# Weight loads split into small pieces and paced by the embedding gathers on the SP queue

A Trainium2 kernel in raw Bass, reviewed for correctness before it was run.

## The reference

~~~python
import numpy as np
import jax
import jax.numpy as jnp
def _softmax(x, axis=-1):
    return jax.nn.softmax(x, axis=axis)
def _gelu(x):
    return jax.nn.gelu(x, approximate=True)
def _silu(x):
    return jax.nn.silu(x)
def _sigmoid(x):
    return jax.nn.sigmoid(x)
def _layernorm(x, axis=-1, eps=1e-05):
    m = jnp.mean(x, axis=axis, keepdims=True)
    v = jnp.var(x, axis=axis, keepdims=True)
    return (x - m) / jnp.sqrt(v + eps)
def _scatter_add(tgt, idx, src, axis=0):
    return tgt.at[idx].add(src)
def _segment_sum(src, seg, n):
    return jax.ops.segment_sum(src, seg, n)
kernel_name = 'mk_dlrm_tower_d1_rec_r8_2ba5e7'
def setup_inputs(seed: int=0):
    np.random.seed(seed)
    _w = jnp.asarray
    def _rec_inputs():
        import jax
        import jax.numpy as jnp
        _tk = jax.random.key(seed)
        dense_ctx = jax.random.normal(jax.random.fold_in(_tk, 190), (512, 16), jnp.float32)
        ids = jnp.stack([jax.random.randint(jax.random.fold_in(_tk, 200 + f), (512,), 0, v, jnp.int32) for f, v in enumerate([1000, 125000, 1000, 125000, 12500, 1000, 125000, 12500, 1250, 12500, 125000, 125000, 12500, 125000, 1000, 12500, 1250, 12500, 1250, 125000, 1250, 125000, 125000, 12500, 125000, 1250, 1000, 12500, 125000, 1250, 125000, 12500, 1250, 1250, 1250, 1000, 1000, 1000, 125000])], axis=1)
        tbl_0 = 0.05 * jax.random.normal(jax.random.fold_in(_tk, 500 + 0), (1000, 16), jnp.float32)
        tbl_1 = 0.05 * jax.random.normal(jax.random.fold_in(_tk, 500 + 1), (125000, 16), jnp.float32)
        tbl_2 = 0.05 * jax.random.normal(jax.random.fold_in(_tk, 500 + 2), (1000, 16), jnp.float32)
        tbl_3 = 0.05 * jax.random.normal(jax.random.fold_in(_tk, 500 + 3), (125000, 16), jnp.float32)
        tbl_4 = 0.05 * jax.random.normal(jax.random.fold_in(_tk, 500 + 4), (12500, 16), jnp.float32)
        tbl_5 = 0.05 * jax.random.normal(jax.random.fold_in(_tk, 500 + 5), (1000, 16), jnp.float32)
        tbl_6 = 0.05 * jax.random.normal(jax.random.fold_in(_tk, 500 + 6), (125000, 16), jnp.float32)
        tbl_7 = 0.05 * jax.random.normal(jax.random.fold_in(_tk, 500 + 7), (12500, 16), jnp.float32)
        tbl_8 = 0.05 * jax.random.normal(jax.random.fold_in(_tk, 500 + 8), (1250, 16), jnp.float32)
        tbl_9 = 0.05 * jax.random.normal(jax.random.fold_in(_tk, 500 + 9), (12500, 16), jnp.float32)
        tbl_10 = 0.05 * jax.random.normal(jax.random.fold_in(_tk, 500 + 10), (125000, 16), jnp.float32)
        tbl_11 = 0.05 * jax.random.normal(jax.random.fold_in(_tk, 500 + 11), (125000, 16), jnp.float32)
        tbl_12 = 0.05 * jax.random.normal(jax.random.fold_in(_tk, 500 + 12), (12500, 16), jnp.float32)
        tbl_13 = 0.05 * jax.random.normal(jax.random.fold_in(_tk, 500 + 13), (125000, 16), jnp.float32)
        tbl_14 = 0.05 * jax.random.normal(jax.random.fold_in(_tk, 500 + 14), (1000, 16), jnp.float32)
        tbl_15 = 0.05 * jax.random.normal(jax.random.fold_in(_tk, 500 + 15), (12500, 16), jnp.float32)
        tbl_16 = 0.05 * jax.random.normal(jax.random.fold_in(_tk, 500 + 16), (1250, 16), jnp.float32)
        tbl_17 = 0.05 * jax.random.normal(jax.random.fold_in(_tk, 500 + 17), (12500, 16), jnp.float32)
        tbl_18 = 0.05 * jax.random.normal(jax.random.fold_in(_tk, 500 + 18), (1250, 16), jnp.float32)
        tbl_19 = 0.05 * jax.random.normal(jax.random.fold_in(_tk, 500 + 19), (125000, 16), jnp.float32)
        tbl_20 = 0.05 * jax.random.normal(jax.random.fold_in(_tk, 500 + 20), (1250, 16), jnp.float32)
        tbl_21 = 0.05 * jax.random.normal(jax.random.fold_in(_tk, 500 + 21), (125000, 16), jnp.float32)
        tbl_22 = 0.05 * jax.random.normal(jax.random.fold_in(_tk, 500 + 22), (125000, 16), jnp.float32)
        tbl_23 = 0.05 * jax.random.normal(jax.random.fold_in(_tk, 500 + 23), (12500, 16), jnp.float32)
        tbl_24 = 0.05 * jax.random.normal(jax.random.fold_in(_tk, 500 + 24), (125000, 16), jnp.float32)
        tbl_25 = 0.05 * jax.random.normal(jax.random.fold_in(_tk, 500 + 25), (1250, 16), jnp.float32)
        tbl_26 = 0.05 * jax.random.normal(jax.random.fold_in(_tk, 500 + 26), (1000, 16), jnp.float32)
        tbl_27 = 0.05 * jax.random.normal(jax.random.fold_in(_tk, 500 + 27), (12500, 16), jnp.float32)
        tbl_28 = 0.05 * jax.random.normal(jax.random.fold_in(_tk, 500 + 28), (125000, 16), jnp.float32)
        tbl_29 = 0.05 * jax.random.normal(jax.random.fold_in(_tk, 500 + 29), (1250, 16), jnp.float32)
        tbl_30 = 0.05 * jax.random.normal(jax.random.fold_in(_tk, 500 + 30), (125000, 16), jnp.float32)
        tbl_31 = 0.05 * jax.random.normal(jax.random.fold_in(_tk, 500 + 31), (12500, 16), jnp.float32)
        tbl_32 = 0.05 * jax.random.normal(jax.random.fold_in(_tk, 500 + 32), (1250, 16), jnp.float32)
        tbl_33 = 0.05 * jax.random.normal(jax.random.fold_in(_tk, 500 + 33), (1250, 16), jnp.float32)
        tbl_34 = 0.05 * jax.random.normal(jax.random.fold_in(_tk, 500 + 34), (1250, 16), jnp.float32)
        tbl_35 = 0.05 * jax.random.normal(jax.random.fold_in(_tk, 500 + 35), (1000, 16), jnp.float32)
        tbl_36 = 0.05 * jax.random.normal(jax.random.fold_in(_tk, 500 + 36), (1000, 16), jnp.float32)
        tbl_37 = 0.05 * jax.random.normal(jax.random.fold_in(_tk, 500 + 37), (1000, 16), jnp.float32)
        tbl_38 = 0.05 * jax.random.normal(jax.random.fold_in(_tk, 500 + 38), (125000, 16), jnp.float32)
        _rk = jax.random.fold_in(_tk, 7)
        W_top1 = 0.0606339 * jax.random.normal(jax.random.fold_in(_tk, 801), (272, 512), jnp.float32)
        W_top2 = 0.0441942 * jax.random.normal(jax.random.fold_in(_tk, 802), (512, 256), jnp.float32)
        W_top3 = 0.0625 * jax.random.normal(jax.random.fold_in(_tk, 803), (256, 1), jnp.float32)
        b_top1 = jnp.zeros((512,), jnp.float32)
        b_top2 = jnp.zeros((256,), jnp.float32)
        return (dense_ctx, ids, tbl_0, tbl_1, tbl_2, tbl_3, tbl_4, tbl_5, tbl_6, tbl_7, tbl_8, tbl_9, tbl_10, tbl_11, tbl_12, tbl_13, tbl_14, tbl_15, tbl_16, tbl_17, tbl_18, tbl_19, tbl_20, tbl_21, tbl_22, tbl_23, tbl_24, tbl_25, tbl_26, tbl_27, tbl_28, tbl_29, tbl_30, tbl_31, tbl_32, tbl_33, tbl_34, tbl_35, tbl_36, tbl_37, tbl_38, W_top1, b_top1, W_top2, b_top2, W_top3)
    dense_ctx, ids, tbl_0, tbl_1, tbl_2, tbl_3, tbl_4, tbl_5, tbl_6, tbl_7, tbl_8, tbl_9, tbl_10, tbl_11, tbl_12, tbl_13, tbl_14, tbl_15, tbl_16, tbl_17, tbl_18, tbl_19, tbl_20, tbl_21, tbl_22, tbl_23, tbl_24, tbl_25, tbl_26, tbl_27, tbl_28, tbl_29, tbl_30, tbl_31, tbl_32, tbl_33, tbl_34, tbl_35, tbl_36, tbl_37, tbl_38, W_top1, b_top1, W_top2, b_top2, W_top3 = _rec_inputs()
    def _L0_rec_setup():
        import jax, jax.numpy as jnp
        import numpy as np
        key = jax.random.key(seed)
        k1, k2, k3 = jax.random.split(key, 3)
        B, M, D = (512, 39, 16)
        H = [128, 128]
        x = jax.random.normal(k1, (B, M, D), dtype=jnp.float32)
        W0 = jax.random.normal(k2, (1, M * M, H[0]), dtype=jnp.float32) * 0.05
        W1 = jax.random.normal(k3, (1, M * H[0], H[1]), dtype=jnp.float32) * 0.05
        return {'x': x, 'W0': W0, 'W1': W1}
    _L0_rec_all = _L0_rec_setup()
    _L0_rec_in = {k: v for k, v in _L0_rec_all.items() if k in ('W0', 'W1')}
    del _L0_rec_all
    return {'dense_ctx': dense_ctx, 'ids': ids, 'tbl_0': tbl_0, 'tbl_1': tbl_1, 'tbl_2': tbl_2, 'tbl_3': tbl_3, 'tbl_4': tbl_4, 'tbl_5': tbl_5, 'tbl_6': tbl_6, 'tbl_7': tbl_7, 'tbl_8': tbl_8, 'tbl_9': tbl_9, 'tbl_10': tbl_10, 'tbl_11': tbl_11, 'tbl_12': tbl_12, 'tbl_13': tbl_13, 'tbl_14': tbl_14, 'tbl_15': tbl_15, 'tbl_16': tbl_16, 'tbl_17': tbl_17, 'tbl_18': tbl_18, 'tbl_19': tbl_19, 'tbl_20': tbl_20, 'tbl_21': tbl_21, 'tbl_22': tbl_22, 'tbl_23': tbl_23, 'tbl_24': tbl_24, 'tbl_25': tbl_25, 'tbl_26': tbl_26, 'tbl_27': tbl_27, 'tbl_28': tbl_28, 'tbl_29': tbl_29, 'tbl_30': tbl_30, 'tbl_31': tbl_31, 'tbl_32': tbl_32, 'tbl_33': tbl_33, 'tbl_34': tbl_34, 'tbl_35': tbl_35, 'tbl_36': tbl_36, 'tbl_37': tbl_37, 'tbl_38': tbl_38, 'W_top1': W_top1, 'b_top1': b_top1, 'W_top2': W_top2, 'b_top2': b_top2, 'W_top3': W_top3, 'L0_rec_W0': _L0_rec_in['W0'], 'L0_rec_W1': _L0_rec_in['W1']}
def reference(dense_ctx, ids, tbl_0, tbl_1, tbl_2, tbl_3, tbl_4, tbl_5, tbl_6, tbl_7, tbl_8, tbl_9, tbl_10, tbl_11, tbl_12, tbl_13, tbl_14, tbl_15, tbl_16, tbl_17, tbl_18, tbl_19, tbl_20, tbl_21, tbl_22, tbl_23, tbl_24, tbl_25, tbl_26, tbl_27, tbl_28, tbl_29, tbl_30, tbl_31, tbl_32, tbl_33, tbl_34, tbl_35, tbl_36, tbl_37, tbl_38, W_top1, b_top1, W_top2, b_top2, W_top3, L0_rec_W0, L0_rec_W1):
    import jax
    import jax.numpy as jnp
    def _L0_rec_ref(x, W0, W1):
        import jax, jax.numpy as jnp
        import numpy as np
        m = x.shape[1]
        x0 = x
        xk = x
        outs = []
        for W in (W0, W1):
            Hk = xk.shape[1]
            Hn = W.shape[-1]
            Wr = W.reshape(m, Hk, Hn)
            xk = jnp.einsum('bid,bjd,ijh->bhd', x0, xk, Wr)
            outs.append(xk)
        result = jnp.concatenate(outs, axis=1)
        return jnp.sum(result, axis=-1)
    e = jnp.stack([tbl_0[ids[:, 0]], tbl_1[ids[:, 1]], tbl_2[ids[:, 2]], tbl_3[ids[:, 3]], tbl_4[ids[:, 4]], tbl_5[ids[:, 5]], tbl_6[ids[:, 6]], tbl_7[ids[:, 7]], tbl_8[ids[:, 8]], tbl_9[ids[:, 9]], tbl_10[ids[:, 10]], tbl_11[ids[:, 11]], tbl_12[ids[:, 12]], tbl_13[ids[:, 13]], tbl_14[ids[:, 14]], tbl_15[ids[:, 15]], tbl_16[ids[:, 16]], tbl_17[ids[:, 17]], tbl_18[ids[:, 18]], tbl_19[ids[:, 19]], tbl_20[ids[:, 20]], tbl_21[ids[:, 21]], tbl_22[ids[:, 22]], tbl_23[ids[:, 23]], tbl_24[ids[:, 24]], tbl_25[ids[:, 25]], tbl_26[ids[:, 26]], tbl_27[ids[:, 27]], tbl_28[ids[:, 28]], tbl_29[ids[:, 29]], tbl_30[ids[:, 30]], tbl_31[ids[:, 31]], tbl_32[ids[:, 32]], tbl_33[ids[:, 33]], tbl_34[ids[:, 34]], tbl_35[ids[:, 35]], tbl_36[ids[:, 36]], tbl_37[ids[:, 37]], tbl_38[ids[:, 38]]], axis=1)
    z = _L0_rec_ref(e, L0_rec_W0, L0_rec_W1)
    z = z.reshape(z.shape[0], -1)
    h = jnp.concatenate([z, dense_ctx], axis=1)
    h = jnp.maximum(h @ W_top1 + b_top1, 0.0)
    h = jnp.maximum(h @ W_top2 + b_top2, 0.0)
    y = h @ W_top3
    return y
_drawn_inputs = setup_inputs
def setup_inputs(seed=0):
    import zlib
    import numpy as np
    out = dict(_drawn_inputs(seed))
    spreads = {'b_top1': (0.0, 0.1), 'b_top2': (0.0, 0.1)}
    factors = {'tbl_0': 4.759,
     'tbl_1': 5.236,
     'tbl_2': 4.703,
     'tbl_3': 4.99,
     'tbl_4': 5.267,
     'tbl_5': 5.099,
     'tbl_6': 4.796,
     'tbl_7': 5.309,
     'tbl_8': 5.497,
     'tbl_9': 4.533,
     'tbl_10': 5.277,
     'tbl_11': 4.873,
     'tbl_12': 4.748,
     'tbl_13': 4.472,
     'tbl_14': 4.839,
     'tbl_15': 4.943,
     'tbl_16': 5.23,
     'tbl_17': 4.85,
     'tbl_18': 5.307,
     'tbl_19': 5.683,
     'tbl_20': 4.85,
     'tbl_21': 5.357,
     'tbl_22': 4.916,
     'tbl_23': 5.132,
     'tbl_24': 4.661,
     'tbl_25': 5.12,
     'tbl_26': 5.058,
     'tbl_27': 5.118,
     'tbl_28': 4.963,
     'tbl_29': 4.933,
     'tbl_30': 5.044,
     'tbl_31': 4.516,
     'tbl_32': 4.983,
     'tbl_33': 4.996,
     'tbl_34': 4.891,
     'tbl_35': 5.225,
     'tbl_36': 4.714,
     'tbl_37': 5.379,
     'tbl_38': 5.062,
     'L0_rec_W1': 5.304}
    for name, (base, spread) in spreads.items():
        noise = np.random.default_rng([zlib.crc32(name.encode()), seed]).standard_normal(out[name].shape)
        drawn = base * np.exp(spread * noise) if base else spread * noise
        out[name] = jnp.asarray(drawn.astype(out[name].dtype))
    for name, factor in factors.items():
        out[name] = (out[name] * factor).astype(out[name].dtype)
    return out
~~~

## The kernel before

This version passed the check below.

~~~python
from contextlib import ExitStack
import numpy as np
import concourse.bass as bass
from concourse import mybir
ALU = mybir.AluOpType
ACT = mybir.ActivationFunctionType
F32 = mybir.dt.float32
F32R = mybir.dt.float32r
BF16 = mybir.dt.bfloat16
I32 = mybir.dt.int32
U32 = mybir.dt.uint32
P = 128
FIELDS = 39
DIM = 16
BATCH = 512
BLOCK = 32
QUARTER = 10
BLOCKS = BATCH // BLOCK
GROUP = 128
GROUPS = BATCH // GROUP
COLS = BLOCK * DIM
SUB = P // DIM
SUBS = BLOCK // SUB
WIDE = FIELDS + 1
TILES = 6
LEFT = FIELDS * (FIELDS + 1) // 2 - TILES * P
QUAD = 32
H1, H2 = 512, 256
def first_of_pair():
    return [p % FIELDS for p in range(P)]
def pair_tiles():
    first = first_of_pair()
    room = {i: TILES * first.count(i) for i in range(FIELDS)}
    partners = {i: [i] if i >= LEFT else [] for i in range(FIELDS)}
    need = {i: room[i] - len(partners[i]) for i in range(FIELDS)}
    open_fields = list(range(FIELDS))
    while open_fields:
        open_fields.sort(key=lambda i: (need[i], i))
        v = open_fields.pop(0)
        wins = need[v]
        for n, w in enumerate(open_fields):
            if n < wins:
                partners[v].append(w)
            else:
                partners[w].append(v)
                need[w] -= 1
        assert 0 <= wins <= len(open_fields)
    assert all(len(partners[i]) == room[i] for i in range(FIELDS))
    tiles = []
    for _ in range(TILES):
        tiles.append([partners[i].pop() for i in first])
    return tiles
def part_row(field, part):
    return QUAD * (field // QUARTER) + part * QUARTER + field % QUARTER
def selections():
    sel = np.zeros((P, TILES + 1, P), np.float32)
    back = np.zeros((P, WIDE), np.float32)
    tiles = [first_of_pair(), *pair_tiles()]
    for n, fields in enumerate(tiles):
        for p, i in enumerate(fields):
            for part in range(3):
                sel[part_row(i, part), n, p] = 1
    for i in range(FIELDS):
        for part in range(3):
            back[part_row(i, part), i] = 1
    return sel, back
def pair_rows():
    first, none = first_of_pair(), FIELDS * FIELDS
    ij = np.full((TILES + 1, P), none)
    ji = np.full((TILES + 1, P), none)
    for t, second in enumerate(pair_tiles()):
        for p, (i, j) in enumerate(zip(first, second)):
            ij[t, p] = i * FIELDS + j
            if i != j:
                ji[t, p] = j * FIELDS + i
    for n in range(3):
        for i in range(LEFT):
            ij[TILES, FIELDS * n + i] = i * FIELDS + i
    return ij, ji
NMLP = 4
STEPS = TILES + 1
TENSOR = dict(first=-3.51, second=(-3.43, -3.32, -3.09, -2.19, -1.71, -0.56),
              tile=(-0.0, 1.0, 2.0, 3.0, 4.0, 6.0), sum_squares=5.68, columns=-0.86, x1=8.68,
              dot=(10.74, 10.9, 11.77, 12.05))
SCALAR = dict(first=-2.73, high=(-1.73, -1.71, -0.8, -0.66, 4.2, 4.84), squares=2.8, sums=6.9, columns=0.41,
              x1=10.57, dot=(12.12, 12.27, 13.05, 13.06))
VECTOR = dict(product=(-4.16, -4.1, -3.16, -1.71, -1.14, -0.22), low=(-2.36, -1.86, -1.18, -0.66, 2.03, 3.28),
              squares=2.5, split=(-6.51, -6.31, -5.53, -5.32, -5.15), columns=0.72, x1=8.88)
GROUP_TENSOR = (dict(layer2=6.22, rate=2.58, tower=(23.18, 26.7, 31.41)),
                dict(layer2=6.11, rate=2.84, tower=(24.45, 27.61, 30.02)),
                dict(layer2=6.49, rate=2.72, tower=(22.71, 30.79, 31.9)))
GROUP_SCALAR = ((23.33, 26.23, 29.15, 32.32), (22.1, 26.57, 28.3, 32.76), (21.63, 26.88, 32.35, 75.59))
GROUP_VECTOR = (23.59, 23.68, 25.09)
def orders(tensor=TENSOR, scalar=SCALAR, vector=VECTOR, group_tensor=GROUP_TENSOR, group_scalar=GROUP_SCALAR,
           group_vector=GROUP_VECTOR):
    pe, act, dve = [], [], []
    for k in range(BLOCKS):
        for items, table in ((pe, tensor), (act, scalar), (dve, vector)):
            for name, steps in table.items():
                if isinstance(steps, float):
                    items.append((STEPS * k + steps, (name, k)))
                else:
                    items.extend((STEPS * k + step, (name, k, n)) for n, step in enumerate(steps))
    for g in range(GROUPS - 1):
        end = STEPS * (GROUP // BLOCK) * (g + 1)
        when = group_tensor[g]
        pe.extend((end + when["layer2"] + i / when["rate"], ("layer2", g, i)) for i in range(FIELDS))
        pe.extend((end + step, ("tower", g, n + 1)) for n, step in enumerate(when["tower"]))
        act.extend((end + step, ("tower", g, n)) for n, step in enumerate(group_scalar[g]))
        dve.append((end + group_vector[g], ("h1", g)))
    return [[what for _, what in sorted(items, key=lambda x: x[0])] for items in (pe, act, dve)]
def build(nc, table, ids, w0_ij, w0_ji, w1, sel, back, ident, dense, wt1, bt1, wt2, bt2, wt3, out):
    ctx = ExitStack()
    with ctx:
        def sb(name, shape, dt=F32):
            return ctx.enter_context(nc.sbuf_tensor(name, shape, dt))
        def bank(name, shape=(P, COLS), dt=F32):
            return ctx.enter_context(nc.psum_tensor(name, list(shape), dt))
        def sem(name):
            return ctx.enter_context(nc.semaphore(name))
        NPROD, NPART, NGATHER, NTURN = 5, 7, 3, 3
        pe_order, act_order, dve_order = orders()
        ids_sb = sb("ids_sb", [P, BLOCKS + 1, QUARTER], I32)
        rows = sb("rows", [P, BLOCKS, QUARTER], I32)
        gathered = sb("gathered", [P, NGATHER, QUARTER, DIM])
        rest = sb("rest", [P, QUARTER, DIM])
        parts = sb("parts", [P, 2, DIM // 2, QUAD, 2], BF16)
        turned = sb("turned", [P, NTURN, COLS], BF16)
        sel_f = sb("sel_f", [P, TILES + 1, P])
        sel_sb = sb("sel_sb", [P, TILES + 1, P], BF16)
        back_f = sb("back_f", [P, WIDE])
        back_sb = sb("back_sb", [P, WIDE], BF16)
        ident_f = sb("ident_f", [P, P])
        w0a = sb("w0a", [P, TILES + 1, P])
        w0b = sb("w0b", [P, TILES + 1, P])
        w0_hi = sb("w0_hi", [P, TILES + 1, P], F32R)
        w0_lo = sb("w0_lo", [P, TILES, P], F32R)
        first = sb("first", [P, 2, COLS])
        prod = sb("prod", [P, NPROD, COLS])
        prod_hi = sb("prod_hi", [P, NPART, COLS], F32R)
        prod_lo = sb("prod_lo", [P, NPART, COLS], F32R)
        square = sb("square", [P, 2, COLS])
        square_parts = sb("square_parts", [P, 2, COLS], F32R)
        x1 = sb("x1", [P, COLS])
        turned_hi = sb("turned_hi", [P, 2, SUBS, P], F32R)
        turned_lo = sb("turned_lo", [P, 2, SUBS, P], F32R)
        columns = sb("columns", [P, 2, SUBS, 2, WIDE], F32R)
        diag = sb("diag", [P, 2, SUBS, 2, SUB * WIDE], F32R)
        dots = sb("dots", [P, 2, WIDE, GROUP])
        w1_sb = sb("w1_sb", [P, FIELDS, P])
        dense_sb = sb("dense_sb", [P, GROUPS, DIM])
        dense_t = sb("dense_t", [DIM, BATCH])
        wt1_sb = sb("wt1_sb", [P, 2, H1])
        wtd_sb = sb("wtd_sb", [DIM, H1])
        wt2_sb = sb("wt2_sb", [P, H1 // P, H2])
        wt3_sb = sb("wt3_sb", [P, H2 // P])
        bt1_sb = sb("bt1_sb", [P, H1 // P])
        bt2_sb = sb("bt2_sb", [P, H2 // P])
        z2 = sb("z2", [P, GROUP])
        h1_dense = sb("h1_dense", [P, H1 // P, GROUP * (GROUPS - 1)])
        h1 = sb("h1", [P, H1 // P, GROUP])
        h2 = sb("h2", [P, H2 // P, GROUP])
        y = sb("y", [1, BATCH])
        copies = [bank(f"copies{i}") for i in range(3)]
        sums = [bank(f"sums{i}") for i in range(2)]
        ring = [bank(f"ring{i}") for i in range(2)]
        tower = bank("tower")
        dense_banks = [*sums, tower, sums[0]]
        h1_banks = [*copies, sums[0]]
        h2_banks = [sums[1], ring[0]]
        y_bank = ring[1]
        ids_in = sem("ids_in")
        sel_in = sem("sel_in")
        w0_in = sem("w0_in")
        w1_in = sem("w1_in")
        dense_in = sem("dense_in")
        tower_in = sem("tower_in")
        block_in = [sem(f"block_in{i}") for i in range(NGATHER)]
        diag_in = [sem(f"diag_in{i}") for i in range(2)]
        stored = sem("stored")
        ready = sem("ready")
        missing = sem("missing")
        zeroed = sem("zeroed")
        rows_ready = sem("rows_ready")
        dense_full = sem("dense_full")
        dense_stored = sem("dense_stored")
        rest_step = sem("rest_step")
        parts_ready = sem("parts_ready")
        turned_ready = sem("turned_ready")
        copied = sem("copied")
        first_ready = sem("first_ready")
        prod_ready = sem("prod_ready")
        hi_ready = sem("hi_ready")
        lo_ready = sem("lo_ready")
        tile_used = sem("tile_used")
        squared = sem("squared")
        square_hi = sem("square_hi")
        square_ready = sem("square_ready")
        square_used = sem("square_used")
        sums_stored = sem("sums_stored")
        ring_full = sem("ring_full")
        ring_drained = sem("ring_drained")
        ring_low = sem("ring_low")
        tower_full = sem("tower_full")
        tower_drained = sem("tower_drained")
        h1_summed = sem("h1_summed")
        last_h1_full = sem("last_h1_full")
        last_h1 = sem("last_h1")
        last_h2_full = sem("last_h2_full")
        last_h2 = [sem(f"last_h2_{n}") for n in range(H2 // P)]
        last_y_full = sem("last_y_full")
        last_y = sem("last_y")
        copy_order = [x for x in pe_order if x[0] in ("first", "second")]
        copy_no = {what: n for n, what in enumerate(copy_order)}
        ring_order = [("dense", 0)] + [x for x in pe_order if x[0] in ("columns", "x1", "dot")]
        ring_no = {what: n for n, what in enumerate(ring_order)}
        low_no = {what: n for n, what in enumerate(x for x in ring_order if x[0] in ("columns", "x1"))}
        def by_sub(of):
            return of[:, 0:SUBS * WIDE].rearrange("p (s i) -> p s i", i=WIDE)
        block = ctx.enter_context(nc.Block())
        @block.sync
        def _(sp):
            sp.dma_start(ids_sb[:], ids).then_inc(ids_in, 16)
            sp.dma_start(sel_f[:], sel).then_inc(sel_in, 16)
            sp.dma_start(back_f[:], back).then_inc(sel_in, 16)
            sp.dma_start(ident_f[:], ident).then_inc(sel_in, 16)
            sp.dma_start(w0a[:], w0_ij).then_inc(w0_in, 16)
            sp.dma_start(w0b[:], w0_ji).then_inc(w0_in, 16)
            sp.dma_start(dense_sb[:], dense.rearrange("(g b) d -> b g d", b=GROUP)).then_inc(dense_in, 16)
            sp.dma_start(wtd_sb[:], wt1[2 * P:2 * P + DIM, :]).then_inc(dense_in, 16)
            sp.dma_start(bt1_sb[:], bt1).then_inc(dense_in, 16)
            def load_weights(k):
                if k == 0:
                    sp.dma_start(wt1_sb[:], wt1[0:2 * P, :].rearrange("(k p) n -> p k n", p=P)).then_inc(tower_in, 16)
                if k == 1:
                    half = FIELDS // 2
                    by_field = w1.rearrange("(i j) h -> j i h", i=FIELDS)
                    sp.dma_start(w1_sb[:, 0:half, :], by_field[:, 0:half, :]).then_inc(w1_in, 16)
                    sp.dma_start(w1_sb[:, half:FIELDS, :], by_field[:, half:FIELDS, :]).then_inc(w1_in, 16)
                if k == 2:
                    sp.dma_start(wt2_sb[:], wt2.rearrange("(k p) n -> p k n", p=P)).then_inc(tower_in, 16)
                    sp.dma_start(wt3_sb[:], wt3).then_inc(tower_in, 16)
                    sp.dma_start(bt2_sb[:], bt2).then_inc(tower_in, 16)
            sp.wait_ge(zeroed, 3)
            for k in range(BLOCKS):
                sp.wait_ge(ring_low, low_no["columns", k] + 1)
                if k >= 2:
                    sp.wait_ge(ring_full, ring_no["dot", k - 2, SUBS - 1] + 1)
                for b in range(SUB):
                    sp.dma_start(diag[DIM * b:DIM * b + DIM, k % 2, :, :, WIDE * b:WIDE * b + WIDE].bitcast(F32),
                                 columns[DIM * b:DIM * b + DIM, k % 2, :, :, :].bitcast(F32))\
                        .then_inc(diag_in[k % 2], 16)
                load_weights(k)
            sp.wait_ge(last_y, 1)
            sp.dma_start(out.rearrange("b o -> o b"), y[:]).then_inc(stored, 16)
            sp.wait_ge(stored, 16)
        @block.gpsimd
        def _(pool):
            pool.memset(gathered[3 * QUAD:P, :, QUARTER - 1, :], 0.0).then_inc(missing, 1)
            pool.wait_ge(rows_ready, 1)
            for k in range(BLOCKS):
                if k >= NGATHER:
                    pool.wait_ge(parts_ready, k - NGATHER + 1)
                for q in range(QUARTER):
                    if k >= 2 and q % 2 == 0:
                        pool.wait_ge(prod_ready, TILES * (k - 2) + q // 2 + 1)
                    n = P if 3 * QUARTER + q < FIELDS else 3 * QUAD
                    pool.indirect_dma_start(
                        gathered[0:n, k % NGATHER, q, :], None, table,
                        bass.IndirectOffsetOnAxis(ap=rows[0:n, k, q:q + 1], axis=0)).then_inc(block_in[k % NGATHER], 16)
        @block.vector
        def _(dve):
            dve.wait_ge(ids_in, 16)
            nc.vector.tensor_tensor(rows[:], ids_sb[:, 0:BLOCKS, :],
                                    ids_sb[:, BLOCKS:BLOCKS + 1, :].broadcast_to([P, BLOCKS, QUARTER]),
                                    ALU.add).then_inc(rows_ready, 1)
            nc.vector.memset(parts[:, :, :, 3 * QUARTER:QUAD, :], 0.0).then_inc(ready, 1)
            dve.wait_ge(sel_in, 48)
            nc.vector.tensor_copy(sel_sb[:], sel_f[:]).then_inc(ready, 1)
            nc.vector.tensor_copy(back_sb[:], back_f[:]).then_inc(ready, 1)
            dve.wait_ge(w0_in, 32)
            nc.vector.tensor_tensor(w0a[:], w0a[:], w0b[:], ALU.add).then_inc(ready, 1)
            dve.wait_ge(ready, 4)
            nc.vector.tensor_copy(w0_hi[:], w0a[:]).then_inc(ready, 1)
            dve.wait_ge(ready, 5)
            nc.vector.tensor_tensor(w0_lo[:], w0a[:, 0:TILES, :], w0_hi[:, 0:TILES, :], ALU.subtract).then_inc(ready, 1)
            nc.vector.tensor_tensor(w0_hi[QUAD:2 * QUAD, TILES, :], w0a[QUAD:2 * QUAD, TILES, :],
                                    w0_hi[QUAD:2 * QUAD, TILES, :], ALU.subtract).then_inc(ready, 1)
            nc.vector.memset(diag[:].bitcast(F32), 0.0).then_inc(zeroed, 1)
            nc.vector.memset(columns[:, :, :, 0, FIELDS:WIDE].bitcast(F32), 1.0).then_inc(zeroed, 1)
            nc.vector.memset(columns[:, :, :, 1, FIELDS:WIDE].bitcast(F32), 0.0).then_inc(zeroed, 1)
            def split(k, step):
                g = gathered[:, k % NGATHER, :, :].rearrange("p q (e t) -> p e q t", t=2)
                r = rest[:].rearrange("p q (e t) -> p e q t", t=2)
                high, middle, low = (parts[:, k % 2, :, QUARTER * n:QUARTER * n + QUARTER, :] for n in range(3))
                if step == 0:
                    dve.wait_ge(block_in[k % NGATHER], 16 * QUARTER * (k // NGATHER + 1))
                    if k == 0:
                        dve.wait_ge(missing, 1)
                    if k >= 2:
                        dve.wait_ge(turned_ready, k - 1)
                    nc.vector.tensor_copy(high, g).then_inc(rest_step, 1)
                if step == 1:
                    dve.wait_ge(rest_step, 3 * k + 1)
                    nc.vector.tensor_tensor(r, g, high, ALU.subtract).then_inc(rest_step, 1)
                if step == 2:
                    dve.wait_ge(rest_step, 3 * k + 2)
                    nc.vector.tensor_copy(middle, r).then_inc(rest_step, 1)
                if step == 3:
                    dve.wait_ge(rest_step, 3 * k + 3)
                    nc.vector.tensor_tensor(low, r, middle, ALU.subtract).then_inc(parts_ready, 1)
                if step == 4:
                    dve.wait_ge(parts_ready, k + 1)
                    if k >= NTURN:
                        was = k - NTURN
                        dve.wait_ge(copied, copy_no["second", was, TILES - 1] + 1)
                        dve.wait_ge(ring_full, ring_no["columns", was] + 1)
                    nc.vector.transpose(turned[:, k % NTURN, :].bitcast(U32).rearrange("p (b e) -> p e b", b=BLOCK),
                                        parts[:, k % 2, :, :, :].rearrange("p e r t -> p e (r t)").bitcast(U32))\
                        .then_inc(turned_ready, 1)
            def product(k, t):
                m = TILES * k + t
                n = copy_no["second", k, t]
                dve.wait_ge(first_ready, k + 1)
                dve.wait_ge(copied, n + 1)
                if m >= NPROD:
                    dve.wait_ge(lo_ready, m - NPROD + 1)
                nc.vector.tensor_tensor(prod[:, m % NPROD, :], first[:, k % 2, :], copies[n % 3][:], ALU.mult)\
                    .then_inc(prod_ready, 1)
            def low(k, t):
                m = TILES * k + t
                dve.wait_ge(hi_ready, m + 1)
                if m >= NPART:
                    dve.wait_ge(tile_used, m - NPART + 1)
                nc.vector.tensor_tensor(prod_lo[:, m % NPART, :], prod[:, m % NPROD, :],
                                        prod_hi[:, m % NPART, :], ALU.subtract).then_inc(lo_ready, 1)
            def square_low(k):
                dve.wait_ge(square_hi, k + 1)
                half = square_parts[64:P, k % 2, :]
                nc.vector.tensor_tensor(half, square[64:P, k % 2, :], half, ALU.subtract).then_inc(square_ready, 1)
            def columns_low(k):
                n = ring_no["columns", k]
                dve.wait_ge(ring_drained, n + 1)
                if k >= 2:
                    dve.wait_ge(diag_in[k % 2], 16 * SUB * (k // 2))
                nc.vector.tensor_tensor(columns[:, k % 2, :, 1, 0:FIELDS], by_sub(ring[n % 2])[:, :, 0:FIELDS],
                                        columns[:, k % 2, :, 0, 0:FIELDS], ALU.subtract).then_inc(ring_low, 1)
            def h1_sum(g):
                dve.wait_ge(tower_full, NMLP * g + 2)
                if g == 0:
                    dve.wait_ge(dense_stored, H1 // P)
                nc.vector.tensor_tensor(h1[:], tower[:].rearrange("p (n b) -> p n b", b=GROUP),
                                        h1_dense[:, :, GROUP * g:GROUP * g + GROUP], ALU.add).then_inc(h1_summed, 1)
            def turned_low(k):
                n = ring_no["x1", k]
                dve.wait_ge(ring_drained, n + 1)
                if k >= 2:
                    dve.wait_ge(ring_full, ring_no["dot", k - 2, SUBS - 1] + 1)
                nc.vector.tensor_tensor(turned_lo[:, k % 2, :, :], ring[n % 2][:].rearrange("p (s h) -> p s h", h=P),
                                        turned_hi[:, k % 2, :, :], ALU.subtract).then_inc(ring_low, 1)
            for what in dve_order:
                {"split": split, "columns": columns_low, "product": product, "low": low,
                 "squares": square_low, "x1": turned_low, "h1": h1_sum}[what[0]](*what[1:])
            dve.wait_ge(tower_in, 16 * 4)
            dve.wait_ge(last_h2_full, 2)
            nc.vector.tensor_scalar(h2[:, 1, :], h2_banks[1][:, 0:GROUP], bt2_sb[:, 1:2], 0.0,
                                    ALU.add, ALU.max).then_inc(last_h2[1], 1)
        @block.scalar
        def _(act):
            def store_columns(k):
                n = ring_no["columns", k]
                act.wait_ge(ring_full, n + 1)
                if k >= 2:
                    act.wait_ge(diag_in[k % 2], 16 * SUB * (k // 2))
                nc.scalar.copy(columns[:, k % 2, :, 0, 0:FIELDS], by_sub(ring[n % 2])[:, :, 0:FIELDS])\
                    .then_inc(ring_drained, 1)
            def store_first(k):
                n = copy_no["first", k]
                act.wait_ge(copied, n + 1)
                if k >= 2:
                    act.wait_ge(prod_ready, TILES * (k - 1))
                    act.wait_ge(squared, k - 1)
                nc.scalar.copy(first[:, k % 2, :], copies[n % 3][:]).then_inc(first_ready, 1)
            def high(k, t):
                m = TILES * k + t
                act.wait_ge(prod_ready, m + 1)
                if m >= NPART:
                    act.wait_ge(tile_used, m - NPART + 1)
                    act.wait_ge(lo_ready, m - NPART + 1)
                nc.scalar.copy(prod_hi[:, m % NPART, :], prod[:, m % NPROD, :]).then_inc(hi_ready, 1)
            def square_both(k):
                act.wait_ge(first_ready, k + 1)
                if k >= 2:
                    act.wait_ge(square_ready, k - 1)
                    act.wait_ge(square_used, k - 1)
                nc.scalar.activation(square[:, k % 2, :], first[:, k % 2, :], ACT.Square).then_inc(squared, 1)
                act.wait_ge(squared, k + 1)
                nc.scalar.copy(square_parts[:, k % 2, :], square[:, k % 2, :]).then_inc(square_hi, 1)
            def store_x1(k):
                act.wait_ge(tile_used, TILES * (k + 1))
                if k:
                    act.wait_ge(ring_full, ring_no["x1", k - 1] + 1)
                nc.scalar.copy(x1[:], sums[k % 2][:]).then_inc(sums_stored, 1)
            def store_turned(k):
                n = ring_no["x1", k]
                act.wait_ge(ring_full, n + 1)
                if k >= 2:
                    act.wait_ge(ring_full, ring_no["dot", k - 2, SUBS - 1] + 1)
                nc.scalar.copy(turned_hi[:, k % 2, :, :], ring[n % 2][:].rearrange("p (s h) -> p s h", h=P))\
                    .then_inc(ring_drained, 1)
            def store_dots(k, s):
                n = ring_no["dot", k, s]
                g, at = divmod(k * BLOCK + s * SUB, GROUP)
                act.wait_ge(ring_full, n + 1)
                if g >= 2 and at == 0:
                    act.wait_ge(tower_full, NMLP * (g - 2) + 2)
                nc.scalar.copy(dots[:, g % 2, :, at:at + SUB].rearrange("p i b -> p b i"),
                               ring[n % 2][:, 0:SUB * WIDE].rearrange("p (b i) -> p b i", i=WIDE))\
                    .then_inc(ring_drained, 1)
            def tower_step(g, step):
                act.wait_ge(tower_full, NMLP * g + step + 1)
                if step == 0:
                    last = nc.scalar.copy(z2[:], tower[:, 0:GROUP])
                if step == 1:
                    act.wait_ge(h1_summed, g + 1)
                    last = nc.scalar.activation(h1[:], h1[:], ACT.Relu)
                if step == 2:
                    for n in range(H2 // P):
                        last = nc.scalar.activation(h2[:, n, :], tower[:, GROUP * n:GROUP * n + GROUP], ACT.Relu,
                                                    bias=bt2_sb[:, n:n + 1])
                if step == 3:
                    last = nc.scalar.copy(y[:, GROUP * g:GROUP * g + GROUP], tower[0:1, 0:GROUP])
                last.then_inc(tower_drained, 1)
            def store_dense():
                act.wait_ge(ring_full, 1)
                nc.scalar.copy(dense_t[:], ring[0][0:DIM, :]).then_inc(ring_drained, 1)
                for n in range(H1 // P):
                    act.wait_ge(dense_full, n + 1)
                    nc.scalar.activation(h1_dense[:, n, :], dense_banks[n][:, 0:GROUP * (GROUPS - 1)], ACT.Identity,
                                         bias=bt1_sb[:, n:n + 1]).then_inc(dense_stored, 1)
            store_dense()
            for what in act_order:
                {"columns": store_columns, "first": store_first,
                 "high": high, "squares": square_both, "sums": store_x1, "x1": store_turned,
                 "dot": store_dots, "tower": tower_step}[what[0]](*what[1:])
            tower_step(GROUPS - 1, 0)
            for n in range(H1 // P):
                act.wait_ge(last_h1_full, n + 1)
                nc.scalar.activation(h1[:, n, :], h1_banks[n][:, 0:GROUP], ACT.Relu,
                                     bias=bt1_sb[:, n:n + 1]).then_inc(last_h1, 1)
            act.wait_ge(last_h2_full, 1)
            nc.scalar.activation(h2[:, 0, :], h2_banks[0][:, 0:GROUP], ACT.Relu, bias=bt2_sb[:, 0:1]).then_inc(last_h2[0], 1)
            act.wait_ge(last_y_full, 1)
            nc.scalar.copy(y[:, GROUP * (GROUPS - 1):], y_bank[0:1, 0:GROUP]).then_inc(last_y, 1)
        @block.tensor
        def _(pe):
            def free_ring(n):
                if n >= 2:
                    was = ring_order[n - 2]
                    if was in low_no:
                        pe.wait_ge(ring_low, low_no[was] + 1)
                    else:
                        pe.wait_ge(ring_drained, n - 1)
            def turn_dense():
                pe.wait_ge(dense_in, 16 * 3)
                pe.wait_ge(sel_in, 48)
                for g in range(GROUPS):
                    mm = pe.transpose(ring[0][0:DIM, GROUP * g:GROUP * g + GROUP], dense_sb[:, g, :], ident_f[:])
                mm.then_inc(ring_full, 1)
                pe.wait_ge(ring_drained, 1)
                for n in range(H1 // P):
                    if n == len(dense_banks) - 1:
                        pe.wait_ge(dense_stored, 1)
                    pe.matmul(dense_banks[n][:, 0:GROUP * (GROUPS - 1)], wtd_sb[:, P * n:P * n + P],
                              dense_t[:, 0:GROUP * (GROUPS - 1)], start=True, stop=True).then_inc(dense_full, 1)
            def fields_by_column(k):
                pe.wait_ge(turned_ready, k + 1)
                n = ring_no["columns", k]
                free_ring(n)
                for s in range(SUBS):
                    mm = pe.matmul(ring[n % 2][:, WIDE * s:WIDE * s + WIDE], turned[:, k % NTURN, P * s:P * s + P], back_sb[:],
                                   start=True, stop=True)
                mm.then_inc(ring_full, 1)
            def copy_rows(what):
                n = copy_no[what]
                kind, k = what[0:2]
                e = 0 if kind == "first" else 1 + what[-1]
                if kind == "first":
                    pe.wait_ge(turned_ready, k + 1)
                if n >= 3:
                    was = copy_order[n - 3]
                    if was[0] == "first":
                        pe.wait_ge(first_ready, was[1] + 1)
                    else:
                        pe.wait_ge(prod_ready, TILES * was[1] + was[2] + 1)
                pe.matmul(copies[n % 3][:], sel_sb[:, e, :], turned[:, k % NTURN, :],
                          start=True, stop=True).then_inc(copied, 1)
            def add_tile(k, t):
                m = TILES * k + t
                if t == 0:
                    pe.wait_ge(ready, 7)
                    if k == 0:
                        pe.wait_ge(dense_stored, H1 // P)
                if t == 0 and k >= 2:
                    pe.wait_ge(sums_stored, k - 1)
                pe.wait_ge(lo_ready, m + 1)
                hi, lo = prod_hi[:, m % NPART, :], prod_lo[:, m % NPART, :]
                to = sums[k % 2][:]
                pe.matmul(to, w0_hi[:, t, :], hi, start=(t == 0), stop=False)
                pe.matmul(to, w0_hi[:, t, :], lo, start=False, stop=False)
                pe.matmul(to, w0_lo[:, t, :], hi, start=False, stop=(t == TILES - 1)).then_inc(tile_used, 1)
            def add_squares(k):
                pe.wait_ge(square_ready, k + 1)
                pe.matmul(sums[k % 2][:], w0_hi[:, TILES, :], square_parts[:, k % 2, :], start=False, stop=False)\
                    .then_inc(square_used, 1)
            def turn_x1(k):
                pe.wait_ge(sums_stored, k + 1)
                n = ring_no["x1", k]
                free_ring(n)
                for s in range(SUBS):
                    mm = pe.transpose(ring[n % 2][:, P * s:P * s + P], x1[:, P * s:P * s + P], ident_f[:])
                mm.then_inc(ring_full, 1)
            def dot(k, s):
                n = ring_no["dot", k, s]
                pe.wait_ge(ring_low, low_no["x1", k] + 1)
                pe.wait_ge(diag_in[k % 2], 16 * SUB * (k // 2 + 1))
                free_ring(n)
                to = ring[n % 2][:, 0:SUB * WIDE]
                hi, lo = turned_hi[:, k % 2, s, :], turned_lo[:, k % 2, s, :]
                pe.matmul(to, hi, diag[:, k % 2, s, 0, :], start=True, stop=False)
                pe.matmul(to, hi, diag[:, k % 2, s, 1, :], start=False, stop=False)
                pe.matmul(to, lo, diag[:, k % 2, s, 0, :], start=False, stop=True).then_inc(ring_full, 1)
            def second_layer(g, i):
                if i == 0:
                    pe.wait_ge(w1_in, 32)
                    if g:
                        pe.wait_ge(tower_drained, NMLP * g)
                    pe.wait_ge(ring_drained, ring_no["dot", 4 * g + 3, SUBS - 1] + 1)
                mm = pe.matmul(tower[:, 0:GROUP], w1_sb[:, i, :], dots[:, g % 2, i, :],
                               start=(i == 0), stop=(i == FIELDS - 1))
                if i == FIELDS - 1:
                    mm.then_inc(tower_full, 1)
            def tower_step(g, step):
                pe.wait_ge(tower_drained, NMLP * g + step)
                if step == 1:
                    if g == 0:
                        pe.wait_ge(tower_in, 16 * 4)
                    for n in range(H1 // P):
                        to, cols = tower[:, GROUP * n:GROUP * n + GROUP], slice(P * n, P * n + P)
                        pe.matmul(to, wt1_sb[:, 0, cols], dots[:, g % 2, FIELDS, :], start=True, stop=False)
                        mm = pe.matmul(to, wt1_sb[:, 1, cols], z2[:], start=False, stop=True)
                if step == 2:
                    for n in range(H2 // P):
                        for j in range(H1 // P):
                            mm = pe.matmul(tower[:, GROUP * n:GROUP * n + GROUP], wt2_sb[:, j, P * n:P * n + P],
                                           h1[:, j, :], start=(j == 0), stop=(j == H1 // P - 1))
                if step == 3:
                    for j in range(H2 // P):
                        mm = pe.matmul(tower[0:1, 0:GROUP], wt3_sb[:, j:j + 1], h2[:, j, :],
                                       start=(j == 0), stop=(j == H2 // P - 1))
                mm.then_inc(tower_full, 1)
            def last_first_layer(n):
                to, cols = h1_banks[n][:, 0:GROUP], slice(P * n, P * n + P)
                pe.matmul(to, wt1_sb[:, 0, cols], dots[:, (GROUPS - 1) % 2, FIELDS, :], start=True, stop=False)
                pe.matmul(to, wtd_sb[:, cols], dense_t[:, GROUP * (GROUPS - 1):], start=False, stop=False)
            turn_dense()
            for what in pe_order:
                if what[0] in ("first", "second"):
                    copy_rows(what)
                else:
                    {"columns": fields_by_column,
                     "tile": add_tile, "sum_squares": add_squares, "x1": turn_x1, "dot": dot,
                     "layer2": second_layer, "tower": tower_step}[what[0]](*what[1:])
            pe.wait_ge(prod_ready, TILES * BLOCKS)
            pe.wait_ge(first_ready, BLOCKS)
            pe.wait_ge(sums_stored, BLOCKS)
            pe.wait_ge(ring_drained, ring_no["dot", BLOCKS - 1, SUBS - 1] + 1)
            last_first_layer(0)
            last_first_layer(1)
            for i in range(FIELDS):
                second_layer(GROUPS - 1, i)
            last_first_layer(2)
            last_first_layer(3)
            pe.wait_ge(tower_drained, NMLP * (GROUPS - 1) + 1)
            for n in range(H1 // P):
                pe.matmul(h1_banks[n][:, 0:GROUP], wt1_sb[:, 1, P * n:P * n + P], z2[:],
                          start=False, stop=True).then_inc(last_h1_full, 1)
            for j in range(H1 // P - 1):
                pe.wait_ge(last_h1, j + 1)
                for n in range(H2 // P):
                    pe.matmul(h2_banks[n][:, 0:GROUP], wt2_sb[:, j, P * n:P * n + P], h1[:, j, :],
                              start=(j == 0), stop=False)
            pe.wait_ge(last_h1, H1 // P)
            for n in range(H2 // P):
                pe.matmul(h2_banks[n][:, 0:GROUP], wt2_sb[:, H1 // P - 1, P * n:P * n + P],
                          h1[:, H1 // P - 1, :], start=False, stop=True).then_inc(last_h2_full, 1)
            for j in range(H2 // P):
                pe.wait_ge(last_h2[j], 1)
                mm = pe.matmul(y_bank[0:1, 0:GROUP], wt3_sb[:, j:j + 1], h2[:, j, :],
                               start=(j == 0), stop=(j == H2 // P - 1))
            mm.then_inc(last_y_full, 1)
def kernel(dense_ctx, ids, W_top1, b_top1, W_top2, b_top2, W_top3, L0_rec_W0, L0_rec_W1, **tables):
    import concourse.bacc as bacc
    from concourse.bass_utils import run_bass_kernel_spmd
    tabs = [np.asarray(tables[f"tbl_{i}"]) for i in range(FIELDS)]
    starts = np.cumsum([0] + [t.shape[0] for t in tabs])[:FIELDS]
    indices = np.zeros((4, BLOCK, BLOCKS + 1, QUARTER), np.int32)
    for f in range(4):
        n = min(QUARTER, FIELDS - QUARTER * f)
        of = np.asarray(ids)[:, QUARTER * f:QUARTER * f + n]
        indices[f, :, :BLOCKS, :n] = of.reshape(BLOCKS, BLOCK, n).transpose(1, 0, 2)
        indices[f, :, BLOCKS, :n] = starts[QUARTER * f:QUARTER * f + n]
    sel, back = selections()
    ij, ji = pair_rows()
    w0 = np.concatenate([np.asarray(L0_rec_W0)[0], np.zeros((1, P), np.float32)])
    arrays = {
        "table": np.concatenate(tabs),
        "ids": indices.reshape(P, BLOCKS + 1, QUARTER),
        "w0_ij": np.ascontiguousarray(w0[ij.T]),
        "w0_ji": np.ascontiguousarray(w0[ji.T]),
        "w1": np.asarray(L0_rec_W1)[0],
        "sel": sel,
        "back": back,
        "ident": np.eye(P, dtype=np.float32),
        "dense": np.asarray(dense_ctx),
        "wt1": np.asarray(W_top1),
        "bt1": np.ascontiguousarray(np.asarray(b_top1).reshape(-1, P).T),
        "wt2": np.asarray(W_top2),
        "bt2": np.ascontiguousarray(np.asarray(b_top2).reshape(-1, P).T),
        "wt3": np.ascontiguousarray(np.asarray(W_top3).reshape(-1, P).T),
    }
    nc = bacc.Bacc("TRN2", target_bir_lowering=False, num_devices=1)
    args = {n: nc.dram_tensor(n, a.shape, mybir.dt.from_np(a.dtype), kind="ExternalInput").ap() for n, a in arrays.items()}
    out = nc.dram_tensor("out", (BATCH, 1), F32, kind="ExternalOutput").ap()
    build(nc, **args, out=out)
    return run_bass_kernel_spmd(nc, [arrays], core_ids=[0]).results[0]["out"]
~~~

## The change

The large tower and second-layer weight loads compete with the row gathers for the same DMA engines early in the run. The change cuts them into pieces (thirteen of W1, two of W_top1, two of W_top2). SP issues each piece only after a further gather of blocks 1, 2 or 3 has landed, so that weights and gathers interleave. W1 is rearranged on the host so that every partition's piece is contiguous, and the final waits are raised to the new number of DMAs.

~~~diff
--- before.py
+++ after.py
@@ -25,8 +25,10 @@
 TILES = 6
 LEFT = FIELDS * (FIELDS + 1) // 2 - TILES * P
 QUAD = 32
 H1, H2 = 512, 256
+THIRD = 3
+W1_EARLY = 7
 def first_of_pair():
     return [p % FIELDS for p in range(P)]
 def pair_tiles():
     first = first_of_pair()
@@ -228,30 +230,44 @@
             sp.dma_start(w0b[:], w0_ji).then_inc(w0_in, 16)
             sp.dma_start(dense_sb[:], dense.rearrange("(g b) d -> b g d", b=GROUP)).then_inc(dense_in, 16)
             sp.dma_start(wtd_sb[:], wt1[2 * P:2 * P + DIM, :]).then_inc(dense_in, 16)
             sp.dma_start(bt1_sb[:], bt1).then_inc(dense_in, 16)
+            def load_w1(n):
+                sp.dma_start(w1_sb[:, THIRD * n:THIRD * n + THIRD, :], w1[:, THIRD * n:THIRD * n + THIRD, :]).then_inc(w1_in, 16)
+            def load_wt1(n):
+                sp.dma_start(wt1_sb[:, n, :], wt1[P * n:P * n + P, :]).then_inc(tower_in, 16)
+            def load_wt2(n):
+                sp.dma_start(wt2_sb[:, 2 * n:2 * n + 2, :], wt2[2 * P * n:2 * P * n + 2 * P, :].rearrange("(k p) n -> p k n", p=P))\
+                    .then_inc(tower_in, 16)
             def load_weights(k):
                 if k == 0:
-                    sp.dma_start(wt1_sb[:], wt1[0:2 * P, :].rearrange("(k p) n -> p k n", p=P)).then_inc(tower_in, 16)
+                    for n in range(W1_EARLY):
+                        sp.wait_ge(block_in[1], 16 * (n + 1))
+                        load_w1(n)
                 if k == 1:
-                    half = FIELDS // 2
-                    by_field = w1.rearrange("(i j) h -> j i h", i=FIELDS)
-                    sp.dma_start(w1_sb[:, 0:half, :], by_field[:, 0:half, :]).then_inc(w1_in, 16)
-                    sp.dma_start(w1_sb[:, half:FIELDS, :], by_field[:, half:FIELDS, :]).then_inc(w1_in, 16)
+                    for n in range(W1_EARLY, FIELDS // THIRD):
+                        sp.wait_ge(block_in[2], 16 * (n - W1_EARLY + 1))
+                        load_w1(n)
+                    for n in range(2):
+                        sp.wait_ge(block_in[2], 16 * (2 * n + 7))
+                        load_wt1(n)
                 if k == 2:
-                    sp.dma_start(wt2_sb[:], wt2.rearrange("(k p) n -> p k n", p=P)).then_inc(tower_in, 16)
+                    for n in range(2):
+                        sp.wait_ge(block_in[0], 16 * (QUARTER + 2 * n + 2))
+                        load_wt2(n)
                     sp.dma_start(wt3_sb[:], wt3).then_inc(tower_in, 16)
                     sp.dma_start(bt2_sb[:], bt2).then_inc(tower_in, 16)
-            sp.wait_ge(zeroed, 3)
             for k in range(BLOCKS):
+                load_weights(k)
+                if k == 0:
+                    sp.wait_ge(zeroed, 3)
                 sp.wait_ge(ring_low, low_no["columns", k] + 1)
                 if k >= 2:
                     sp.wait_ge(ring_full, ring_no["dot", k - 2, SUBS - 1] + 1)
                 for b in range(SUB):
                     sp.dma_start(diag[DIM * b:DIM * b + DIM, k % 2, :, :, WIDE * b:WIDE * b + WIDE].bitcast(F32),
                                  columns[DIM * b:DIM * b + DIM, k % 2, :, :, :].bitcast(F32))\
                         .then_inc(diag_in[k % 2], 16)
-                load_weights(k)
             sp.wait_ge(last_y, 1)
             sp.dma_start(out.rearrange("b o -> o b"), y[:]).then_inc(stored, 16)
             sp.wait_ge(stored, 16)
         @block.gpsimd
@@ -360,9 +376,9 @@
                                         turned_hi[:, k % 2, :, :], ALU.subtract).then_inc(ring_low, 1)
             for what in dve_order:
                 {"split": split, "columns": columns_low, "product": product, "low": low,
                  "squares": square_low, "x1": turned_low, "h1": h1_sum}[what[0]](*what[1:])
-            dve.wait_ge(tower_in, 16 * 4)
+            dve.wait_ge(tower_in, 16 * 6)
             dve.wait_ge(last_h2_full, 2)
             nc.vector.tensor_scalar(h2[:, 1, :], h2_banks[1][:, 0:GROUP], bt2_sb[:, 1:2], 0.0,
                                     ALU.add, ALU.max).then_inc(last_h2[1], 1)
         @block.scalar
@@ -531,9 +547,9 @@
                 pe.matmul(to, hi, diag[:, k % 2, s, 1, :], start=False, stop=False)
                 pe.matmul(to, lo, diag[:, k % 2, s, 0, :], start=False, stop=True).then_inc(ring_full, 1)
             def second_layer(g, i):
                 if i == 0:
-                    pe.wait_ge(w1_in, 32)
+                    pe.wait_ge(w1_in, 16 * (FIELDS // THIRD))
                     if g:
                         pe.wait_ge(tower_drained, NMLP * g)
                     pe.wait_ge(ring_drained, ring_no["dot", 4 * g + 3, SUBS - 1] + 1)
                 mm = pe.matmul(tower[:, 0:GROUP], w1_sb[:, i, :], dots[:, g % 2, i, :],
@@ -543,9 +559,9 @@
             def tower_step(g, step):
                 pe.wait_ge(tower_drained, NMLP * g + step)
                 if step == 1:
                     if g == 0:
-                        pe.wait_ge(tower_in, 16 * 4)
+                        pe.wait_ge(tower_in, 16 * 6)
                     for n in range(H1 // P):
                         to, cols = tower[:, GROUP * n:GROUP * n + GROUP], slice(P * n, P * n + P)
                         pe.matmul(to, wt1_sb[:, 0, cols], dots[:, g % 2, FIELDS, :], start=True, stop=False)
                         mm = pe.matmul(to, wt1_sb[:, 1, cols], z2[:], start=False, stop=True)
@@ -617,9 +633,9 @@
         "table": np.concatenate(tabs),
         "ids": indices.reshape(P, BLOCKS + 1, QUARTER),
         "w0_ij": np.ascontiguousarray(w0[ij.T]),
         "w0_ji": np.ascontiguousarray(w0[ji.T]),
-        "w1": np.asarray(L0_rec_W1)[0],
+        "w1": np.ascontiguousarray(np.asarray(L0_rec_W1)[0].reshape(FIELDS, P, P).transpose(1, 0, 2)),
         "sel": sel,
         "back": back,
         "ident": np.eye(P, dtype=np.float32),
         "dense": np.asarray(dense_ctx),
~~~

## The check

The check is the build for the chip, then a run in the instruction-level simulator with its race detector on. The run must end, and the outputs must be finite and agree with the reference within bounds. The ways it can end:

A. it passes
B. a data race: two accesses to the same memory (SBUF, PSUM or DRAM) that nothing orders, a PSUM bank conflict among them
C. a semaphore race: a wait that different increments can meet, or an increment or clear that is not ordered with a wait and can change what the wait sees
D. deadlock or hang: instructions wait on each other for ever, whether the build finds the cycle, the simulator stops, or the run times out
E. NaN or inf turns up in an output or on the way
F. wrong values: finite, but they differ from the reference by more than the check allows
G. a read of memory that was never written or still holds another tile's data, or an access out of bounds
H. the build refuses the kernel: no space, an operand or instruction that the hardware rules do not allow, or a check of the builder such as low-precision accumulation
I. the chip stops the program with an error

## The review, before the run

**Paced waits on `block_in` (least trust).** Pool issues ten gathers per block, each with `.then_inc(block_in[k % NGATHER], 16)`. For blocks 0 and 1 nothing in the `q` loop holds them back: the `prod_ready` wait needs `k >= 2`. All ten gathers of block 1 can therefore be in flight on `block_in[1]` together.

SP now runs `sp.wait_ge(block_in[1], 16 * (n + 1))` for n = 0..6, so it waits at 16, 32, ..., 112 of a final 160. The Trainium skill's DMA page says a DMA's sixteen engines finish independently, and that two DMAs in flight on one semaphore can fill each other's count. A value of 16 may be one whole gather or parts of several, so no wait names a definite set of increments.

Block 2 is paced by `prod_ready` only at even `q`, and that wait says nothing about an earlier gather having landed. The waits on `block_in[2]` at 16..96, 112 and 144 are therefore equally loose. So are those on `block_in[0]` at 192 and 224, which are gathers 12 and 14 of blocks 0 and 3.

SP reads no gathered data, so values do not depend on which gather landed. A detector that requires each wait to be met by one definite set of increments would still object.

The earlier code never waits on a partial DMA count. `sel_in` is awaited at 48 although the first copy needs only `sel_f`. `dense_in` is awaited at 48, `tower_in` at its full count, `diag_in` at whole rounds of eight, and `block_in` at multiples of 160. The new waits are the only exceptions.

**Deadlock.**
- k = 0: block 1's gathers need only `rows_ready`, which needs `ids`, issued first on SP. The move of `sp.wait_ge(zeroed, 3)` after the loads is harmless.
- k = 1: the largest wait is 144, nine gathers of block 2. The ninth (q = 8) needs `prod_ready >= 5`, which is product (0,4). That product has m = 4 < `NPROD` and needs no diagonal DMA.
- k = 2: 224 needs q = 3 of block 3, hence `prod_ready >= 8` and `parts_ready >= 1`. Products (1,0) and (1,1) stand at about 2.84 and 2.90 in DVE order. The first PE use of a diagonal is dot (0,0) at 10.74, and its DMAs are issued at k = 0. No cycle was found.

**Counts.** W1 has 7 + 6 = 13 loads, and `FIELDS // THIRD` = 13, so the wait at 208 is full. `tower_in` receives 2 + 2 + 1 + 1 = 6 increments of 16; both waits were raised to `16 * 6`. These are full counts and safe.

**Layout.** The host array is `reshape(FIELDS, P, P).transpose(1, 0, 2)`, that is (j, i, h), equal to the old `"(i j) h -> j i h"`. Slices of three fields cover 0..38 exactly. `wt1[P * n:P * n + P, :]` fills `wt1_sb[:, n, :]`. Two 256-row pieces of `wt2` fill `wt2_sb[:, 0:2]` and `[:, 2:4]`. All safe.

**Data ordering.** Each weight tile is written once and read only after a full-count wait: `second_layer` for `w1_sb`, and `tower_step(0, 1)` for `wt1_sb`, `wt2_sb`, `wt3_sb` and PE's later readers. DVE repeats the `tower_in` wait before `bt2_sb`. ACT reads `bt2_sb` only after `tower_full`, which follows PE's wait. The `diag` writes keep their `ring_low` and `ring_full` waits.

**Memory and numerics.** No tile, bank, dtype or arithmetic changed. The W1 DMA is [128, 3, 128] fp32 with contiguous runs of 1536 bytes per partition. Nothing here suggests a refusal or uninitialised read.

**What decides.** If the detector treats Pool's gathers on one queue as completing in order, the partial waits are definite and the kernel passes. The skill's DMA page says completion is not FIFO, and the old code's full-count discipline points the same way.

A 0.30, B 0.03, C 0.60, D 0.03, E 0.005, F 0.01, G 0.01, H 0.01, I 0.005

Forecast: C.

## The result

The version failed with a semaphore race.

~~~text
SemaphoreRace: SP (I-62) waits for semaphore $107 block_in1 >= 16, which can be met by Pool (I-295) (incremented it to 16) and also by Pool (I-322) (incremented it to 160): on hardware the wait may pass after either.
~~~

## The repair

A later version passed the same check. Against the failing version:

~~~diff
--- before.py
+++ after.py
@@ -27,7 +27,6 @@
 QUAD = 32
 H1, H2 = 512, 256
 THIRD = 3
-W1_EARLY = 7
 def first_of_pair():
     return [p % FIELDS for p in range(P)]
 def pair_tiles():
@@ -239,25 +238,21 @@
                 sp.dma_start(wt2_sb[:, 2 * n:2 * n + 2, :], wt2[2 * P * n:2 * P * n + 2 * P, :].rearrange("(k p) n -> p k n", p=P))\
                     .then_inc(tower_in, 16)
             def load_weights(k):
-                if k == 0:
-                    for n in range(W1_EARLY):
-                        sp.wait_ge(block_in[1], 16 * (n + 1))
+                for t in range(TILES):
+                    n = TILES * k + t
+                    sp.wait_ge(prod_ready, n + 1)
+                    if n < FIELDS // THIRD:
                         load_w1(n)
-                if k == 1:
-                    for n in range(W1_EARLY, FIELDS // THIRD):
-                        sp.wait_ge(block_in[2], 16 * (n - W1_EARLY + 1))
-                        load_w1(n)
-                    for n in range(2):
-                        sp.wait_ge(block_in[2], 16 * (2 * n + 7))
-                        load_wt1(n)
-                if k == 2:
-                    for n in range(2):
-                        sp.wait_ge(block_in[0], 16 * (QUARTER + 2 * n + 2))
-                        load_wt2(n)
-                    sp.dma_start(wt3_sb[:], wt3).then_inc(tower_in, 16)
-                    sp.dma_start(bt2_sb[:], bt2).then_inc(tower_in, 16)
+                    elif t in (1, 2):
+                        load_wt1(t - 1)
+                    elif t in (3, 4):
+                        load_wt2(t - 3)
+                    else:
+                        sp.dma_start(wt3_sb[:], wt3).then_inc(tower_in, 16)
+                        sp.dma_start(bt2_sb[:], bt2).then_inc(tower_in, 16)
             for k in range(BLOCKS):
-                load_weights(k)
+                if k < 3:
+                    load_weights(k)
                 if k == 0:
                     sp.wait_ge(zeroed, 3)
                 sp.wait_ge(ring_low, low_no["columns", k] + 1)
~~~

## Which parts matter

Each of these was run through the same check:

- only the part of the repair at lines 242 to 260 (from `if k == 0:`) of the failing version: passed the check

## Why

**The fault.** The lines at fault are the partial-count waits in `load_weights`. For k = 0 they read `for n in range(W1_EARLY):` and `sp.wait_ge(block_in[1], 16 * (n + 1))`. The threshold 16 occurs there only for n = 0, so the reported wait is the one before the first `load_w1`.

`block_in[1]` is raised by Pool's gathers through `.then_inc(block_in[k % NGATHER], 16)`. Block 1 has ten gathers, so it takes the semaphore from 0 to 160. The next user of that semaphore is block 4. Its first gather stands behind `pool.wait_ge(parts_ready, k - NGATHER + 1)`, here `parts_ready >= 2`. That count follows DVE's split of block 1, which itself waits for `block_in[1]` at 160. So both Pool instructions in the message, the one that raised the semaphore to 16 and the one that raised it to 160, are gathers of block 1.

**Why the wait is ambiguous.** For k = 1 the only waits in Pool's loop are switched off: `k >= NGATHER` and `k >= 2` are both false. Pool therefore issues all ten gathers without waiting for any of them, and no wait puts their increments of the semaphore in order. The simulator's run happened to complete one at 16 and another at 160. But a gather's sixteen engines finish independently, so parts of several gathers in flight can also bring the count to 16. The wait at 16 thus names no particular gather, which is what the tool reports.

The other paced waits have the same form: `block_in[1]` at 32 to 112, `block_in[2]` at 16 to 96, 112 and 144, and `block_in[0]` at 192 and 224. For blocks 2 and 3 Pool's `prod_ready` gates space out the issue of the gathers but do not wait for an earlier one of the same block to land. The check stopped at the first wait, so whether it would report these as well was not run.

**The repair.** In place of every partial wait on `block_in`, the new body waits with `sp.wait_ge(prod_ready, n + 1)`. Only DVE's `product` raises `prod_ready`, by 1 each time, on one engine that works through its list in order. The value n + 1 can therefore come only from product number n, and each wait names one event. This cures the ambiguity rather than hiding it. It also changes what paces the loads: products of blocks 0 to 2 instead of landed gathers.

The counts still fit. Over k = 0, 1, 2 the index n runs from 0 to 17. Values 0 to 12 issue the thirteen W1 pieces. Value 12 is k = 2, t = 0, so t = 1, 2 load the two W_top1 pieces (its first 256 rows), t = 3, 4 the two halves of W_top2, and t = 5 the last two small tensors. That is 13 increments of 16 on `w1_in` and 6 on `tower_in`, matching the waits.

The guard `if k < 3:` belongs to this body. Without it, later blocks would take the `elif` and `else` branches again and rewrite the weight tiles; that variant was not run.

The part covering lines 242 to 260, which holds the new body and the guard, passed the check alone. What remains is the deletion of `W1_EARLY = 7`, which is then unused and has nothing to do with the fault.

**Not settled.** The run does not show whether a smaller change would pass, for example keeping the pacing on `block_in` but only at multiples of 160. Nor does it show how the two pacings compare in speed.

## On a chip

Probably no wrong values: SP reads no gathered data, and every reader of the weight tiles stands behind a wait for the full count on `w1_in` or `tower_in`, so a wait that passes early only issues a weight load sooner than planned. The ambiguity itself is real on silicon, since the Trainium skill's DMA page ("DMA: Bandwidth & Descriptors") says the engines of a DMA finish independently and that two DMAs in flight on one semaphore can fill each other's count. The harmlessness rests on reading the code; no chip run is shown.

## The review in hindsight

The review was right and named the reported wait. The deciding step was asking what holds Pool back between the gathers of block 1. It found that nothing does, because "the `prod_ready` wait needs `k >= 2`", and so concluded that "no wait names a definite set of increments".

It then compared the new waits with the DMA waits of the earlier code and found no partial count among those. That separated a new habit from one the check had already accepted. It also saw that harmless data flow does not excuse the wait.

There is one small slip: "16, 32, ..., 112 of a final 160". The figure 160 is the count after block 1 only; blocks 4, 7, 10 and 13 raise the same semaphore further. The argument does not depend on it, because block 4 is held until block 1 has been split. The review left that step unstated.

## What to carry to other kernels

When a change adds a wait on a DMA semaphore, count how many DMAs on it can be in flight at that moment. If these were issued without waiting for one another, and the threshold is above the count already waited for but below the count that they reach together with those already landed, different completions can meet it, and the check can report a semaphore race even where the waiter touches none of the data, as it did here. To pace work, wait on a count raised by the compute instructions of one in-order engine, as `prod_ready` is here, or give each in-flight DMA its own semaphore, as the Trainium skill's DMA page advises.
